# A change to a kernel

A Trainium2 kernel in Tile. Each change is traced through the code before it is run; then its result is given, and at the end why.

## The inputs

From the reference program:

~~~python
kernel_name = 'mk_adaln_ffn_d2_seqx_r2_0e5e32'
~~~

The reference program's inputs, by name, type and shape:

~~~text
x: float32 [32, 128, 1024]
itok_B_1_198: int32 [32]
itok_B_0_6: int32 [32]
L0_cond_weights: float32 [200, 128, 128]
L0_ffn_gate_w: float32 [64, 1024]
L0_ffn_wg: float32 [64, 1024, 384]
L0_ffn_wu: float32 [64, 1024, 384]
L0_ffn_wd: float32 [64, 384, 1024]
L1_cond_W: float32 [1024, 1024]
L1_cond_A: float32 [8, 16, 1024]
L1_cond_Bm: float32 [8, 1024, 16]
L1_cond_scalings: float32 [8]
L1_ffn_base_w: float32 [1024, 1024]
L1_ffn_base_b: float32 [1024]
L1_ffn_router_w: float32 [8, 1024]
L1_ffn_router_b: float32 [8]
L1_ffn_lora_A: float32 [8, 1024, 16]
L1_ffn_lora_B: float32 [8, 16, 1024]
~~~

## The kernel

This version passes the check below.

~~~python
from contextlib import ExitStack
import concourse.bass as bass
import concourse.tile as tile
from concourse import mybir
from concourse.masks import make_identity
from concourse._compat import with_exitstack
F32 = mybir.dt.float32
I32 = mybir.dt.int32
U32 = mybir.dt.uint32
AF = mybir.ActivationFunctionType
ALU = mybir.AluOpType
AX = mybir.AxisListType
PSUM = bass.MemoryType.PSUM
DRAM = bass.MemoryType.DRAM
P = 128
NB = 32
NT = NB * P
H = 1024
HC = H // P
E = 64
K = 8
I = 384
IC = I // P
CAP = 256
NJ = CAP // P
LOW = -3.0e38
LORA_SCALING = 2.0
E2 = 8
R = 16
GB = 4
NX = E2 * R + E2
NO = H + NX
BLOCKS = [(0, 388), (388, 776), (776, NO)]
PIECES = [(0, 126), (126, 320), (320, 512)]
BW = 388
NS = BLOCKS[1][1]
NA = NX + R
HH = HC // 2
KC = HC + 2
NQP = NB // 2
Q = 32
NQ = P // Q
W4 = H // NQ
@with_exitstack
def kernel_body(
    ctx: ExitStack,
    tc: tile.TileContext,
    x: bass.AP,
    cond: bass.AP,
    adapter: bass.AP,
    cond_w: bass.AP,
    x_q: bass.AP,
    gate_w: bass.AP,
    wg: bass.AP,
    wu: bass.AP,
    wd: bass.AP,
    WB: bass.AP,
    AT: bass.AP,
    scal: bass.AP,
    head_w: bass.AP,
    base_b: bass.AP,
    router_b: bass.AP,
    lora_B: bass.AP,
    out: bass.AP,
):
    nc = tc.nc
    dram = ctx.enter_context(tc.tile_pool(name="dram", bufs=1, space=DRAM))
    const = ctx.enter_context(tc.tile_pool(name="const", bufs=1))
    comb = ctx.enter_context(tc.tile_pool(name="comb", bufs=1))
    hbuf = dram.tile([NT + P, H], F32, name="hbuf")
    ybuf = dram.tile([NT + P, H], F32, name="ybuf")
    ranks = dram.tile([E, NB + 1, 2, P], F32, name="ranks")
    cwbuf = dram.tile([P, HC, NS], F32, name="cwbuf")
    ident = const.tile([P, P], F32, name="ident")
    make_identity(nc, ident)
    ones = const.tile([P, P], F32, name="ones")
    nc.gpsimd.memset(ones, 1.0)
    pcol = const.tile([P, 1], F32, name="pcol")
    nc.gpsimd.iota(
        pcol, pattern=[[0, 1]], base=0, channel_multiplier=1, allow_small_or_imprecise_dtypes=True
    )
    iota_t = const.tile([P, P], F32, name="iota_t")
    nc.gpsimd.iota(
        iota_t, pattern=[[1, P]], base=0, channel_multiplier=0, allow_small_or_imprecise_dtypes=True
    )
    row0 = const.tile([P, E], F32, name="row0")
    nc.gpsimd.iota(
        row0,
        pattern=[[NB + 1, E]],
        base=0,
        channel_multiplier=0,
        allow_small_or_imprecise_dtypes=True,
    )
    slotc = const.tile([P, NJ], F32, name="slotc")
    nc.gpsimd.iota(
        slotc,
        pattern=[[P, NJ]],
        base=0,
        channel_multiplier=1,
        allow_small_or_imprecise_dtypes=True,
    )
    quad = const.tile([P, 1], F32, name="quad")
    over = const.tile([P, NQ - 1], F32, name="over")
    for q in range(1, NQ):
        nc.vector.tensor_scalar(over[:, q - 1 : q], pcol, float(q * Q), None, ALU.is_ge)
    nc.vector.tensor_reduce(quad, over, AX.X, ALU.add)
    inquad = const.tile([P, 1], F32, name="inquad")
    nc.vector.tensor_scalar(inquad, quad, -float(Q), pcol, ALU.mult, ALU.add)
    mytok = const.tile([P, 1], F32, name="mytok")
    nc.vector.tensor_scalar(mytok, inquad, float(NQ), quad, ALU.mult, ALU.add)
    upon = const.tile([P, P], F32, name="upon")
    nc.vector.tensor_scalar(upon, iota_t, mytok, None, ALU.is_ge)
    order = const.tile([P, P], F32, name="order")
    nc.vector.tensor_scalar(order, iota_t, mytok, None, ALU.is_equal)
    qrow = const.tile([P, 1], F32, name="qrow")
    nc.vector.tensor_scalar(qrow, quad, float(P), None, ALU.mult)
    qmask = const.tile([P, NQ], F32, name="qmask")
    nc.vector.tensor_scalar(qmask, iota_t[:, 0:NQ], quad, None, ALU.is_equal)
    spread = const.tile([P, P], F32, name="spread")
    nc.gpsimd.iota(
        spread,
        pattern=[[0, NQ], [1, Q]],
        base=0,
        channel_multiplier=0,
        allow_small_or_imprecise_dtypes=True,
    )
    nc.vector.tensor_scalar(spread, spread, inquad, None, ALU.is_equal)
    cond_i = const.tile([P, NB], I32, name="cond_i")
    nc.sync.dma_start(cond_i, cond.to_broadcast([P, NB]))
    cond_rows = const.tile([P, NB], I32, name="cond_rows")
    nc.vector.tensor_scalar(cond_rows, cond_i, float(P), pcol, ALU.mult, ALU.add)
    adapter_i = const.tile([P, NB], I32, name="adapter_i")
    scal_bc = const.tile([P, E2], F32, name="scal_bc")
    adapter_rows = const.tile([P, NB], I32, name="adapter_rows")
    adapter_f = const.tile([P, NB], F32, name="adapter_f")
    smask = const.tile([P, NB, E2], F32, name="smask")
    own = const.tile([P, HC], F32, name="own")
    far = const.tile([P, 1], F32, name="far")
    rb_bc = const.tile([P, E2], F32, name="rb_bc")
    G_sb = comb.tile([P, NO], F32, name="G_sb")
    wpool = ctx.enter_context(ExitStack())
    wts = wpool.enter_context(tc.tile_pool(name="wts", bufs=2, side="right"))
    fpool = ctx.enter_context(ExitStack())
    fs = fpool.enter_context(tc.tile_pool(name="fs", bufs=1))
    pf = fpool.enter_context(tc.tile_pool(name="pf", bufs=1, space=PSUM))
    slot_tok = fs.tile([P, E * NJ], I32, name="slot_tok")
    slot_w = fs.tile([P, E * NJ], F32, name="slot_w")
    slot_row = fs.tile([P, E * NJ * NQ], I32, name="slot_row")
    upto = fs.tile([P, E, NB], F32, name="upto")
    def head_block(n):
        lo, hi = BLOCKS[n]
        hw = wts.tile([P, HC * BW], F32, name=f"hw_{n}", tag="wg")
        hw = hw[:, 0 : HC * (hi - lo)].rearrange("p (j o) -> p j o", j=HC)
        sync.dma_start(hw, head_w[:, lo:hi].rearrange("(j p) o -> p j o", p=P))
        return hw
    def left_block(u, k, tag):
        wb = wts.tile([P, 3, HC, P], F32, name=f"WB_{u}_{k}", tag=tag)
        sync.dma_start(wb, WB[:, 3 * k : 3 * k + 3, :, :])
        return [wb[:, d, :, :] for d in range(3)]
    def multiplied(n, d, hw, left, pool, tag, pe):
        w = BLOCKS[n][1] - BLOCKS[n][0]
        pcw = pool.tile([P, 512], F32, name=f"pcw_{n}_{d}", tag=tag)[:, 0:w]
        for j in range(HC):
            if j == HC // 2:
                yield
            pe.matmul(pcw, left[d][:, j, :], hw[:, j, :], start=(j == 0), stop=(j == HC - 1))
        yield pcw
    def kept(ins):
        tc.keep_in_program_order(ins)
        return ins
    class InOrder:
        def __init__(self, engine):
            self.engine = engine
        def __getattr__(self, name):
            op = getattr(self.engine, name)
            return lambda *args, **kw: kept(op(*args, **kw))
    dve, pe, act, pool, sync = (
        InOrder(e) for e in (nc.vector, nc.tensor, nc.scalar, nc.gpsimd, nc.sync)
    )
    def looked_up(es):
        n = len(es)
        u = es[0]
        some = upto[:, u : u + n, :]
        batch = fs.tile([P, n, NJ], F32, name=f"batch_{u}", tag="batch", bufs=3)
        rank = fs.tile([P, n, NJ], F32, name=f"rank_{u}", tag="rank", bufs=3)
        for j in range(NJ):
            past = fs.tile([P, n, NB], F32, name=f"past_{u}_{j}", tag="past")
            dve.tensor_scalar(past, some, slotc[:, j : j + 1], None, ALU.is_le)
            dve.tensor_reduce(batch[:, :, j], past, AX.X, ALU.add)
            dve.tensor_tensor(past, past, some, ALU.mult)
            dve.tensor_reduce(rank[:, :, j], past, AX.X, ALU.max)
            dve.tensor_scalar(
                rank[:, :, j], rank[:, :, j], -1.0, slotc[:, j : j + 1], ALU.mult, ALU.add
            )
        row = fs.tile([P, n, NJ], I32, name=f"row_{u}", tag="row", bufs=3)
        dve.tensor_tensor(
            row, batch, row0[:, u : u + n].unsqueeze(2).to_broadcast([P, n, NJ]), ALU.add
        )
        return {"u": u, "n": n, "batch": batch, "rank": rank, "row": row, "rk": None, "got": 0}
    def fetched(some, count):
        if some["rk"] is None:
            some["rk"] = fs.tile(
                [P, some["n"] * NJ, 2, P], F32, name=f"rkg_{some['u']}", tag="rkg"
            )
        for s in range(some["got"], some["got"] + count):
            kept(
                nc.gpsimd.indirect_dma_start(
                    out=some["rk"][:, s, :, :].rearrange("p i t -> p (i t)"),
                    out_offset=None,
                    in_=ranks.rearrange("e b i t -> (e b) (i t)"),
                    in_offset=bass.IndirectOffsetOnAxis(
                        ap=some["row"][:, s // NJ, s % NJ : s % NJ + 1], axis=0
                    ),
                )
            )
        some["got"] += count
    def found(some, lo, hi):
        u = some["u"] + lo
        n = (hi - lo) * NJ
        flat = some["batch"][:, lo:hi, :].rearrange("p e j -> p (e j)")
        rank = some["rank"][:, lo:hi, :].rearrange("p e j -> p (e j)")
        rk = some["rk"][:, lo * NJ : hi * NJ, :, :]
        hit = fs.tile([P, n, P], F32, name=f"hit_{u}", tag="hit")
        place = fs.tile([P, n], F32, name=f"place_{u}", tag="place")
        dve.tensor_tensor(
            hit, rk[:, :, 0, :], rank.unsqueeze(2).to_broadcast([P, n, P]), ALU.is_le
        )
        dve.tensor_reduce(place, hit, AX.X, ALU.add)
        yield
        dve.tensor_tensor(
            hit,
            iota_t.unsqueeze(1).to_broadcast([P, n, P]),
            place.unsqueeze(2).to_broadcast([P, n, P]),
            ALU.is_equal,
        )
        dve.tensor_tensor(hit, hit, rk[:, :, 1, :], ALU.mult)
        yield
        mine = slice(u * NJ, u * NJ + n)
        dve.tensor_reduce(slot_w[:, mine], hit, AX.X, ALU.add)
        empty = fs.tile([P, n], F32, name=f"empty_{u}", tag="empty")
        dve.tensor_scalar(empty, flat, float(NB), pcol, ALU.is_equal, ALU.mult)
        dve.tensor_tensor(place, place, empty, ALU.add)
        tok = fs.tile([P, n], F32, name=f"tok_{u}", tag="tok")
        dve.scalar_tensor_tensor(tok, flat, float(P), place, ALU.mult, ALU.add)
        quarter = fs.tile([P, n], F32, name=f"quarter_{u}", tag="quarter")
        dve.scalar_tensor_tensor(quarter, flat, float(NQ * P), place, ALU.mult, ALU.add)
        byq = fs.tile([P, n, NQ], F32, name=f"byq_{u}", tag="byq")
        dve.tensor_tensor(
            byq,
            quarter.unsqueeze(2).to_broadcast([P, n, NQ]),
            qmask.unsqueeze(1).to_broadcast([P, n, NQ]),
            ALU.mult,
        )
        dve.tensor_copy(slot_tok[:, mine], tok)
        some["byq"] = (u, n, byq)
    def rows_spread(some):
        u, n, byq = some["byq"]
        prow = pf.tile([P, 512], F32, name=f"prow_{u}", tag="prow")[:, 0 : n * NQ]
        pe.matmul(
            prow, spread, byq.rearrange("p s q -> p (s q)"), start=True, stop=True
        )
        some["prow"] = (slice(u * NJ * NQ, (u * NJ + n) * NQ), prow)
    def found_at_once(some, lo, hi):
        for _ in found(some, lo, hi):
            pass
    def placed(some):
        rows, prow = some["prow"]
        dve.tensor_scalar(slot_row[:, rows], prow, qrow, None, ALU.add)
    quarters = hbuf.rearrange("n (a w) -> (n a) w", a=NQ)
    def gathered(e):
        halves = []
        for j in range(NJ):
            xin = fs.tile([P, NQ, W4], F32, name=f"xin_{e}_{j}", tag="xin", bufs=4)
            for q in range(NQ):
                s = (e * NJ + j) * NQ + q
                kept(
                    nc.gpsimd.indirect_dma_start(
                        out=xin[:, q, :],
                        out_offset=None,
                        in_=quarters,
                        in_offset=bass.IndirectOffsetOnAxis(
                            ap=slot_row[:, s : s + 1], axis=0
                        ),
                    )
                )
            halves.append(xin)
        return halves
    ppool = ExitStack()
    pa_big = ppool.enter_context(tc.tile_pool(name="pa_big", bufs=4, space=PSUM))
    pa_sm = ppool.enter_context(tc.tile_pool(name="pa_sm", bufs=3, space=PSUM))
    with (
        tc.tile_pool(name="a1", bufs=1) as a1,
        tc.tile_pool(name="a6", bufs=6) as a6,
        tc.tile_pool(name="a2", bufs=2) as a2,
    ):
        xs, ws, hTs, hqs, plogs, tops, lefts_of, exs, masks, wts_of = ({} for _ in range(10))
        def loaded_batch(b):
            ws[b] = a6.tile([P, P], F32, name=f"w_{b}", tag="w_b")
            pool.indirect_dma_start(
                out=ws[b],
                out_offset=None,
                in_=cond_w,
                in_offset=bass.IndirectOffsetOnAxis(ap=cond_rows[:, b : b + 1], axis=0),
            )
            xs[b] = a6.tile([P, HC, P], F32, name=f"x_{b}", tag="x_q")
            queue = pool if 2 <= b < 6 else sync
            queue.dma_start(xs[b].rearrange("p j c -> p (j c)"), x_q[b])
        def carried(b):
            sync.dma_start(ybuf[b * P : (b + 1) * P, :], x[b])
        def mixed(b):
            hT = a2.tile([P, HC, P], F32, name=f"hT_{b}", tag="hT", bufs=4)
            x_b, w_b = xs.pop(b), ws.pop(b)
            for n in range(2):
                ph = pa_big.tile([P, HH, P], F32, name=f"ph_{b}_{n}", tag="big")
                for j in range(HH):
                    pe.matmul(ph[:, j, :], x_b[:, n * HH + j, :], w_b, start=True, stop=True)
                act.copy(hT[:, n * HH : (n + 1) * HH, :], ph)
            hTs[b] = hT
        def as_rows(b):
            hqs[b] = a2.tile([P, NQ, HC, Q], F32, name=f"hq_{b}", tag="hq", bufs=3)
            dve.transpose(
                hqs[b].rearrange("p b j c -> p j b c"),
                hTs[b].rearrange("p j (b i) -> p j b i", i=Q),
            )
        def stored(b):
            act.dma_start(
                hbuf[b * P : (b + 1) * P, :], hqs.pop(b).rearrange("p b j c -> p (b j c)")
            )
        def logits(b):
            g, t = divmod(b, GB)
            if t == 0:
                plogs[g] = pa_sm.tile([P, GB, E], F32, name=f"plog_{g}", tag="sm")
            hT = hTs[b]
            for j in range(HC):
                pe.matmul(
                    plogs[g][:, t, :],
                    hT[:, j, :],
                    gw_sb[:, j, :],
                    start=(j == 0),
                    stop=(j == HC - 1),
                )
        def topped(b):
            g, t = divmod(b, GB)
            if t == 0:
                tops[g] = a2.tile([P, GB, K], F32, name=f"top_{g}", tag="top")
                lefts_of[g] = a2.tile([P, GB, E], F32, name=f"left_{g}", tag="left")
            dve.max(tops[g][:, t, :], plogs[g][:, t, :])
            dve.match_replace(lefts_of[g][:, t, :], tops[g][:, t, :], plogs[g][:, t, :], LOW)
            if t == GB - 1:
                nmax = a2.tile([P, GB], F32, name=f"nmax_{g}", tag="nmax")
                dve.tensor_scalar(nmax, tops[g][:, :, 0], -1.0, None, ALU.mult)
                masks[g] = a2.tile([P, GB, E], F32, name=f"mask_{g}", tag="mask")
                dve.tensor_scalar(masks[g], lefts_of[g], LOW, None, ALU.is_equal)
                exs[g] = nmax
        def powers(g):
            nmax = exs[g]
            exs[g] = a2.tile([P, GB, E], F32, name=f"ex_{g}", tag="ex")
            for t in range(GB):
                act.activation(
                    exs[g][:, t, :], plogs[g][:, t, :], AF.Exp, bias=nmax[:, t : t + 1]
                )
        def weights_of(g):
            wt = a2.tile([P, GB, E], F32, name=f"wt_{g}", tag="wt")
            dve.tensor_tensor(wt, exs[g], masks[g], ALU.mult)
            wsum = a2.tile([P, GB], F32, name=f"wsum_{g}", tag="wsum")
            dve.tensor_reduce(wsum, wt, AX.X, ALU.add)
            rsum = a2.tile([P, GB], F32, name=f"rsum_{g}", tag="rsum")
            dve.reciprocal(rsum, wsum)
            dve.tensor_tensor(wt, wt, rsum.unsqueeze(2).to_broadcast([P, GB, E]), ALU.mult)
            wts_of[g] = wt
        def counted(g):
            mask, wt = masks[g], wts_of[g]
            pcnt = pf.tile([P, 512], F32, name=f"pcnt_{g}", tag="prow")
            pcnt = pcnt[:, 0 : GB * E].rearrange("p (t e) -> p t e", t=GB)
            pe.matmul(pcnt, ones, mask, start=True, stop=True)
            for t in range(GB):
                b = g * GB + t
                if b == 0:
                    dve.tensor_copy(upto[:, :, b], pcnt[:, t, :])
                else:
                    dve.tensor_tensor(upto[:, :, b], upto[:, :, b - 1], pcnt[:, t, :], ALU.add)
            for i in range(2):
                rk_sb = a2.tile([E, 2, 2, P], F32, name=f"rk_{g}_{i}", tag="rk")
                prk = pa_sm.tile([E, 2, 2, P], F32, name=f"prk_{g}_{i}", tag="sm")
                for t in range(2):
                    pe.matmul(prk[:, t, 0, :], mask[:, 2 * i + t, :], upon, start=True, stop=True)
                    pe.matmul(prk[:, t, 1, :], wt[:, 2 * i + t, :], order, start=True, stop=True)
                act.copy(rk_sb, prk)
                two = slice(g * GB + 2 * i, g * GB + 2 * i + 2)
                act.dma_start(ranks[:, two, :, :], rk_sb)
        def combined(n, d):
            lo, hi = BLOCKS[n]
            halves = multiplied(n, d, hws[n], lefts, pa_big, "big", pe)
            next(halves)
            yield
            pcw = next(halves)
            if d < HC:
                cw = fs.tile([P, BW], F32, name=f"cw_{n}_{d}", tag="cw", bufs=3)[:, 0 : hi - lo]
                act.copy(cw, pcw)
                act.dma_start(cwbuf[:, d, lo:hi], cw)
            else:
                act.copy(G_sb[:, lo:hi], pcw)
            yield
        loaded_batch(0)
        gw_sb = a1.tile([P, HC, E], F32, name="gw_sb")
        sync.dma_start(gw_sb.rearrange("p j e -> p (j e)"), gate_w)
        for b in range(1, 6):
            loaded_batch(b)
        zeros = a1.tile([P, 256], F32, name="zeros")
        dve.memset(zeros, 0.0)
        pad = a1.tile([E, 2, P], F32, name="pad")
        dve.memset(pad[:, 0, :], float(NT))
        dve.memset(pad[:, 1, :], 0.0)
        rest = [(0, d) for d in range(HC + 1)]
        copies = iter(range(NB))
        def some_rows():
            for _ in combined(*rest.pop(0)):
                pass
        for b in range(NB):
            mixed(b)
            if b >= 1:
                as_rows(b - 1)
                stored(b - 1)
            if b >= 2:
                logits(b - 2)
            if b >= 3:
                topped(b - 3)
            g, t = divmod(b - 7, GB)
            if t == 0 and g >= 0:
                powers(g)
                weights_of(g)
            elif t == 1 and g >= 0:
                counted(g)
            if b + 6 < NB:
                loaded_batch(b + 6)
            if b == 2:
                hws = {0: head_block(0)}
                lefts = left_block("a", 0, "wd")
            if b == 5:
                lefts += left_block("a", 1, "wd")
            if b == 9:
                lefts += left_block("a", 2, "wu")
            if b == 22:
                hws[1] = head_block(1)
            if b >= 10:
                carried(next(copies))
            if b in (8, 11, 14, 17, 20, 23, 26):
                some_rows()
            if b == 25:
                for buf in (hbuf, ybuf):
                    pool.dma_start(
                        buf[NT : NT + P, :].rearrange("p (n c) -> p n c", c=256),
                        zeros.unsqueeze(1).to_broadcast([P, H // 256, 256]),
                    )
                pool.dma_start(ranks[:, NB, :, :], pad)
        logits(NB - 2)
        counted(NB // GB - 2)
        as_rows(NB - 1)
        stored(NB - 1)
        topped(NB - 3)
        topped(NB - 2)
        some_rows()
        logits(NB - 1)
        topped(NB - 1)
        powers(NB // GB - 1)
        weights_of(NB // GB - 1)
        some_rows()
        counted(NB // GB - 1)
    part = {0: looked_up([0, 1, 2, 3])}
    fetched(part[0], 2 * NJ)
    nc.sync.dma_start(adapter_i, adapter.to_broadcast([P, NB]))
    nc.sync.dma_start(scal_bc, scal.to_broadcast([P, E2]))
    nc.sync.dma_start(rb_bc, router_b.to_broadcast([P, E2]))
    def batch_needs():
        dve.tensor_scalar(adapter_rows, adapter_i, float(P), pcol, ALU.mult, ALU.add)
        dve.tensor_copy(adapter_f, adapter_i)
        dve.tensor_tensor(
            smask,
            adapter_f.unsqueeze(2).to_broadcast([P, NB, E2]),
            iota_t[:, 0:E2].unsqueeze(1).to_broadcast([P, NB, E2]),
            ALU.is_equal,
        )
        dve.tensor_tensor(
            smask, smask, scal_bc.unsqueeze(1).to_broadcast([P, NB, E2]), ALU.mult
        )
        dve.tensor_scalar(own, iota_t[:, 0:HC], float(Q), inquad, ALU.mult, ALU.add)
        dve.tensor_scalar(far, quad, float(W4), None, ALU.mult)
        dve.tensor_scalar(own, own, far, None, ALU.add)
    with (
        tc.tile_pool(name="b1", bufs=1, reuse_waits="tile") as b1,
        tc.tile_pool(name="b2", bufs=2, reuse_waits="tile") as b2,
        ExitStack() as bpool,
    ):
        def columns(e, halves):
            xT = b2.tile([P, HC, CAP], F32, name=f"xT_{e}", tag="xT")
            for j in range(NJ):
                dve.transpose(
                    xT[:, :, j * P : (j + 1) * P].rearrange("p j (q r) -> p q j r", r=Q),
                    halves[j].rearrange("p q (j c) -> p q j c", c=Q),
                )
            return xT
        def loaded(e):
            wg_sb = wts.tile([P, HC * BW], F32, name=f"wg_{e}", tag="wg")
            queue = sync if e == 0 else nc.sync
            queue.dma_start(wg_sb[:, 0 : HC * I], wg[e])
            wg_sb = wg_sb[:, 0 : HC * I].rearrange("p (j i) -> p j i", j=HC)
            wu_sb = wts.tile([P, HC, I], F32, name=f"wu_{e}", tag="wu")
            queue.dma_start(wu_sb.rearrange("p j i -> p (j i)"), wu[e])
            if e == 0:
                for b in copies:
                    carried(b)
            wd_sb = wts.tile([P, IC, H], F32, name=f"wd_{e}", tag="wd")
            queue.dma_start(wd_sb.rearrange("p i h -> p (i h)"), wd[e])
            return wg_sb, wu_sb, wd_sb
        def weight_sums(e, wg_sb, wu_sb, right):
            b11, b21 = wg_sb[:, 0:HH, :], wg_sb[:, HH:HC, :]
            b12, b22 = wu_sb[:, 0:HH, :], wu_sb[:, HH:HC, :]
            t1, t2, t4 = (
                b1.tile([P, HH, I], F32, name=f"t{k}_{e}", tag=f"t{k}") for k in (1, 2, 4)
            )
            right.update({1: b11, 2: b21, 3: b22, 4: t4, 5: t1, 6: t2, 7: b12})
            yield dve.tensor_tensor(t1, b12, b11, ALU.subtract)
            yield dve.tensor_tensor(b12, b22, b12, ALU.subtract)
            yield dve.tensor_tensor(t2, b22, t1, ALU.subtract)
            yield dve.tensor_tensor(t4, b21, t2, ALU.subtract)
        def token_sums(e, xT, left):
            a11, a12 = xT[:, 0:HH, 0:P], xT[:, HH:HC, 0:P]
            a21, a22 = xT[:, 0:HH, P:CAP], xT[:, HH:HC, P:CAP]
            s1, s2, s4 = (
                b1.tile([P, HH, P], F32, name=f"s{k}_{e}", tag=f"s{k}") for k in (1, 2, 4)
            )
            left.update({1: a11, 2: a12, 3: s4, 4: a22, 5: s1, 6: s2, 7: a21})
            yield dve.tensor_tensor(s1, a21, a22, ALU.add)
            yield dve.tensor_tensor(a21, a11, a21, ALU.subtract)
            yield dve.tensor_tensor(s2, s1, a11, ALU.subtract)
            yield dve.tensor_tensor(s4, a12, s2, ALU.subtract)
        def product(into, k, left, right, js=range(HH), start=False, stop=False):
            for j in js:
                pe.matmul(
                    into,
                    left[k][:, j, :],
                    right[k][:, j, :],
                    start=(start and j == 0),
                    stop=(stop and j == HH - 1),
                    skip_group_check=True,
                )
        def bank(e, tag, width, bufs=1):
            return pb.tile([P, 512], F32, name=f"p{tag}_{e}", tag=tag, bufs=bufs)[:, 0:width]
        def kept_copy(e, name, src, width=I):
            out = b1.tile([P, width], F32, name=f"{name}_{e}", tag=name)
            act.copy(out, src)
            return out
        def sigmoid(e, name, gate):
            h = b1.tile([P, I], F32, name=f"{name}_{e}", tag=name)
            act.activation(h, gate, AF.Sigmoid)
            return h
        def added(one, other):
            dve.tensor_tensor(one, one, other, ALU.add)
            return one
        def weighed(e, j, h, up):
            s = e * NJ + j
            dve.scalar_tensor_tensor(h, h, slot_w[:, s : s + 1], up, ALU.mult, ALU.mult)
        def gated(e, x, p1, left, right, tokens, weights, downs):
            v = bank(e, "v", I)
            product(v, 5, left, right, start=True)
            p5 = kept_copy(e, "p5", v)
            late = e == 0
            for _ in range(0 if late else 2):
                next(weights, None)
            for _ in downs:
                pass
            product(x, 6, left, right)
            u2 = kept_copy(e, "u2", x)
            y = bank(e, "y", I)
            product(y, 2, left, right, start=True, stop=True)
            gate1 = added(p1, y)
            product(x, 7, left, right)
            u3 = kept_copy(e, "u3", x)
            h1 = sigmoid(e, "h1", gate1)
            next(tokens, None)
            if e == 0:
                rows_spread(part[0])
                placed(part[0])
            dve.tensor_tensor(h1, h1, gate1, ALU.mult)
            up2 = added(u3, p5)
            product(v, 3, left, right, stop=True)
            up1 = added(u2, v)
            weighed(e, 0, h1, up1)
            searched(e)
            product(x, 4, left, right, stop=True)
            h2 = sigmoid(e, "h2", x)
            gate2 = kept_copy(e, "gate2", x)
            dve.tensor_tensor(h2, h2, gate2, ALU.mult)
            weighed(e, 1, h2, up2)
            next(tokens, None)
            next(tokens, None)
            for _ in range(3 if late else 0 if e in find or e in look else 1):
                next(weights, None)
            return h1, h2
        def turned(e, j, h):
            pt = pb.tile([P, 4, P], F32, name=f"pth_{e}_{j}", tag="pth")
            for i in range(IC):
                pe.transpose(pt[:, i, :], h[:, i * P : (i + 1) * P], ident)
            hT = b1.tile([P, IC + j, P], F32, name=f"hT{j}_{e}", tag=f"hT{j}")
            act.copy(hT[:, 0:IC, :], pt[:, 0:IC, :])
            return hT
        def down_sums(e, wd_sb, right):
            b11, b12 = wd_sb[:, 0, 0:512], wd_sb[:, 0, 512:H]
            b21, b22 = wd_sb[:, 1, 0:512], wd_sb[:, 1, 512:H]
            t1, t2, t4 = (
                b1.tile([P, 512], F32, name=f"td{k}_{e}", tag=f"td{k}") for k in (1, 2, 4)
            )
            right.update({1: b11, 2: b21, 3: b22, 4: t4, 5: t1, 6: t2, 7: b12})
            yield dve.tensor_tensor(t1, b12, b11, ALU.subtract)
            yield dve.tensor_tensor(t2, b22, t1, ALU.subtract)
            yield dve.tensor_tensor(b12, b22, b12, ALU.subtract)
            yield dve.tensor_tensor(t4, b21, t2, ALU.subtract)
        def down(e, h, wd_sb, right, following, tokens, weights):
            def term(into, left, cols, start=False, stop=False):
                pe.matmul(into, left, cols, start=start, stop=stop, skip_group_check=True)
            third = [wd_sb[:, 2, 0:512], wd_sb[:, 2, 512:H]]
            hT0 = turned(e, 0, h[0])
            x1 = q1 = None
            if following is not None:
                x1 = bank(e + 1, "x", I, bufs=3)
                product(x1, 1, *following, range(0, HH // 2), start=True)
            x = bank(f"{e}d", "x", 512, bufs=3)
            term(x, hT0[:, 0, :], right[1], start=True)
            p1 = kept_copy(e, "p1d", x, 512)
            if following is not None:
                product(x1, 1, *following, range(HH // 2, HH))
            if e in place:
                rows_spread(part[place[e]])
            hT1 = turned(e, 1, h[1])
            if following is not None:
                q1 = kept_copy(e + 1, "p1", x1)
            s1, s2, s4 = (
                b1.tile([P, P], F32, name=f"sd{k}_{e}", tag=f"sd{k}") for k in (1, 2, 4)
            )
            dve.tensor_tensor(s1, hT1[:, 0, :], hT1[:, 1, :], ALU.add)
            dve.tensor_tensor(s2, s1, hT0[:, 0, :], ALU.subtract)
            dve.tensor_tensor(
                hT1[:, 0:4:3, :], hT0[:, 0:3:2, :], hT1[:, 0:3:2, :], ALU.subtract
            )
            dve.tensor_tensor(s4, hT0[:, 1, :], s2, ALU.subtract)
            if e in place:
                placed(part[place[e]])
            next(tokens, None)
            for _ in weights:
                pass
            o = [b2.tile([P, H], F32, name=f"o_{e}_{j}", tag=f"o{j}", bufs=1) for j in range(NJ)]
            y = bank(f"{e}d", "y", 512)
            term(y, hT0[:, 1, :], right[2], start=True)
            v = bank(f"{e}d", "v", 512)
            term(v, hT1[:, 2, :], third[1], start=True)
            term(x, s2, right[6])
            u2 = kept_copy(e, "u2d", x, 512)
            term(v, s1, right[5])
            p5 = kept_copy(e, "p5d", v, 512)
            term(y, hT0[:, 2, :], third[0], stop=True)
            term(x, hT1[:, 0, :], right[7])
            u3 = kept_copy(e, "u3d", x, 512)
            dve.tensor_tensor(o[0][:, 0:512], p1, y, ALU.add)
            term(v, s4, right[3])
            term(v, hT1[:, 3, :], third[1], stop=True)
            dve.tensor_tensor(o[1][:, 512:H], u3, p5, ALU.add)
            term(x, hT1[:, 1, :], right[4])
            term(x, hT1[:, 2, :], third[0], stop=True)
            dve.tensor_tensor(o[0][:, 512:H], u2, v, ALU.add)
            act.copy(o[1][:, 0:512], x)
            return x1, q1, o
        fetch, find, place, look = {}, {}, {}, {}
        for k in range(1, E // 4):
            for e, count in ((4 * k - 8, 4), (4 * k - 7, 4)):
                if k > 1:
                    fetch.setdefault(e, []).append((k, count))
            for e in (4 * k - 5, 4 * k - 4, 4 * k - 3):
                find.setdefault(max(e, 0), []).append(k)
            place[4 * k - 3] = k
            if k > 1:
                look[max(4 * k - 10, 0)] = k
        search = {}
        def searched(e):
            for k in find.get(e, ()):
                if k not in search:
                    search[k] = found(part[k], 0, 4)
                next(search[k], None)
            if e in look:
                part[look[e]] = looked_up(list(range(4 * look[e], 4 * look[e] + 4)))
        mine = loaded(0)
        left, right = {}, {}
        for d in range(HC + 1):
            step = combined(1, d)
            next(step)
            if d == 1:
                batch_needs()
            elif d == 2:
                found_at_once(part[0], 0, 1)
                rows_spread(part[0])
                placed(part[0])
                xin = gathered(0)
            elif d == 3:
                fetched(part[0], 2 * NJ)
                found_at_once(part[0], 1, 2)
                rows_spread(part[0])
                for _ in weight_sums(0, *mine[:2], right):
                    pass
                placed(part[0])
                halves = gathered(1)
                xT = columns(0, xin)
                for _ in token_sums(0, xT, left):
                    pass
            next(step)
        ppool.close()
        pb = bpool.enter_context(tc.tile_pool(name="pb", bufs=1, space=PSUM, reuse_waits="tile"))
        x1 = bank(0, "x", I, bufs=3)
        product(x1, 1, left, right, start=True)
        p1 = kept_copy(0, "p1", x1)
        found_at_once(part[0], 2, 4)
        part[1] = looked_up([4, 5, 6, 7])
        fetched(part[1], 4 * NJ)
        for e in range(E):
            wd_sb = mine[2]
            following = ({}, {})
            tokens = weights = iter(())
            if e + 1 < E:
                mine = loaded(e + 1)
                xT = columns(e + 1, halves)
                tokens = token_sums(e + 1, xT, following[0])
                weights = weight_sums(e + 1, *mine[:2], following[1])
            if 0 < e < E - 2:
                halves = gathered(e + 2)
            downs = {}
            h = gated(e, x1, p1, left, right, tokens, weights, down_sums(e, wd_sb, downs))
            if e == 0:
                halves = gathered(e + 2)
            left, right = following
            x1, p1, o = down(e, h, wd_sb, downs, following if e + 1 < E else None, tokens, weights)
            for j in range(NJ):
                s = e * NJ + j
                kept(
                    nc.gpsimd.indirect_dma_start(
                        out=ybuf,
                        out_offset=bass.IndirectOffsetOnAxis(ap=slot_tok[:, s : s + 1], axis=0),
                        in_=o[j],
                        in_offset=None,
                        compute_op=ALU.add,
                    )
                )
                if j == 0:
                    for k, count in fetch.get(e, ()):
                        fetched(part[k], count)
    fpool.close()
    c1 = ctx.enter_context(tc.tile_pool(name="c1", bufs=1, reuse_waits="tile"))
    c2 = ctx.enter_context(tc.tile_pool(name="c2", bufs=2, reuse_waits="tile"))
    pc_p = ctx.enter_context(tc.tile_pool(name="pc_p", bufs=4, space=PSUM, reuse_waits="tile"))
    pc_x = ctx.enter_context(tc.tile_pool(name="pc_x", bufs=1, space=PSUM, reuse_waits="tile"))
    pc_t = ctx.enter_context(tc.tile_pool(name="pc_t", bufs=2, space=PSUM, reuse_waits="tile"))
    X0 = c1.tile([P, KC, 2 * P], F32, name="X_0", tag="X")
    chan = c1.tile([P, 2, 512], F32, name="chan")
    BM = c1.tile([P, KC, 2, 512], F32, name="BM")
    pxw = [c1.tile([P, HC, NA], F32, name=f"pxw_{i}") for i in range(2)]
    step = c1.tile([P, HC], F32, name="step")
    dve.tensor_scalar(step, iota_t[:, 0:HC], float(P), None, ALU.mult)
    dve.tensor_tensor(
        chan.rearrange("p n (k c) -> p (n k) c", c=P),
        iota_t.unsqueeze(1).to_broadcast([P, HC, P]),
        step.unsqueeze(2).to_broadcast([P, HC, P]),
        ALU.add,
    )
    t1, t2, t4 = (c1.tile([P, KC // 2, 512], F32, name=f"ts{k}") for k in (1, 2, 4))
    def rows_of(k):
        return BM.rearrange("p (c k) n w -> p k c n w", k=2)[:, k]
    def map_sums(lo, hi):
        b11, b12 = rows_of(0)[:, :, 0, lo:hi], rows_of(0)[:, :, 1, lo:hi]
        b21, b22 = rows_of(1)[:, :, 0, lo:hi], rows_of(1)[:, :, 1, lo:hi]
        yield dve.tensor_tensor(t1[:, :, lo:hi], b12, b11, ALU.subtract)
        dve.tensor_tensor(t2[:, :, lo:hi], b22, t1[:, :, lo:hi], ALU.subtract)
        dve.tensor_tensor(b12, b22, b12, ALU.subtract)
        yield dve.tensor_tensor(t4[:, :, lo:hi], b21, t2[:, :, lo:hi], ALU.subtract)
    right = {
        1: rows_of(0)[:, :, 0, :],
        2: rows_of(1)[:, :, 0, :],
        3: rows_of(1)[:, :, 1, :],
        4: t4,
        5: t1,
        6: t2,
        7: rows_of(0)[:, :, 1, :],
    }
    def with_ones(d, lo, hi, src):
        dve.scalar_tensor_tensor(
            BM[:, d, :, lo:hi], chan[:, :, lo:hi], own[:, d : d + 1], src, ALU.is_equal, ALU.add
        )
    def loaded_x1(q, side):
        rows = ybuf[q * 2 * P : (q + 1) * 2 * P, :]
        xq = side.tile([P, 2 * NQ, W4], F32, name=f"xq_{q}", tag="xq", bufs=1)
        for a in range(NQ):
            nc.sync.dma_start(
                xq[a * Q : (a + 1) * Q, :, :],
                rows[:, a * W4 : (a + 1) * W4].rearrange("(q r) w -> r q w", r=Q),
            )
        return xq
    def own_maps(q):
        ab = c2.tile([P, 2, HC * R], F32, name=f"ab_{q}", tag="ab")
        for t in range(2):
            b = 2 * q + t
            pool.indirect_dma_start(
                out=ab[:, t, :],
                out_offset=None,
                in_=AT,
                in_offset=bass.IndirectOffsetOnAxis(ap=adapter_rows[:, b : b + 1], axis=0),
            )
        return ab
    def turned_x1(q, xq, side):
        X = X0 if q == 0 else side.tile([P, KC, 2 * P], F32, name=f"X_{q}", tag="X", bufs=1)
        for t in range(2):
            dve.transpose(
                X[:, 0:HC, t * P : (t + 1) * P].rearrange("p j (q r) -> p q j r", r=Q),
                xq[:, t * NQ : (t + 1) * NQ, :].rearrange("p q (j c) -> p q j c", c=Q),
            )
        return X
    def inner(q, X, ab):
        px = pc_x.tile([P, 2, NA], F32, name=f"px_{q}", tag="px")
        for t in range(2):
            act.copy(
                pxw[t][:, :, NX:NA], ab[:, t, :].rearrange("p (j r) -> p j r", j=HC)
            )
            for j in range(HC):
                pe.matmul(
                    px[:, t, :],
                    X[:, j, t * P : (t + 1) * P],
                    pxw[t][:, j, :],
                    start=(j == 0),
                    stop=(j == HC - 1),
                )
        pxs = c2.tile([P, 2, NX], F32, name=f"pxs_{q}", tag="pxs")
        act.copy(pxs, px[:, :, 0:NX])
        xm = c2.tile([P, 2, E2, R], F32, name=f"xm_{q}", tag="xm")
        dve.tensor_tensor(
            xm,
            px[:, :, NX:NA].unsqueeze(2).to_broadcast([P, 2, E2, R]),
            smask[:, 2 * q : 2 * q + 2, :].unsqueeze(3).to_broadcast([P, 2, E2, R]),
            ALU.mult,
        )
        return pxs, xm
    def turned_in(q, X, chunk, m):
        pt = pc_t.tile([P, 2, P], F32, name=f"pt_{q}_{chunk}", tag="pt")
        for t in range(2):
            pe.transpose(pt[:, t, :], m[:, t].rearrange("p e r -> p (e r)"), ident)
        act.copy(X[:, chunk, :], pt.rearrange("p t c -> p (t c)"))
    def corrected(q, X, pxs):
        pg = pc_x.tile([P, 2, NX], F32, name=f"pg_{q}", tag="pg")
        for t in range(2):
            pe.matmul(
                pg[:, t, :],
                X[:, HC + 1, t * P : (t + 1) * P],
                G_sb[:, 0:NX],
                start=True,
                stop=True,
            )
        return pg
    def routed(q, pxs, pg):
        dve.tensor_tensor(pxs, pxs, pg, ALU.add)
        lg = c2.tile([P, 2, E2], F32, name=f"lg_{q}", tag="lg")
        dve.tensor_tensor(
            lg, pxs[:, :, E2 * R : NX], rb_bc.unsqueeze(1).to_broadcast([P, 2, E2]), ALU.add
        )
        nmax = c2.tile([P, 2], F32, name=f"nmaxc_{q}", tag="nmaxc")
        dve.tensor_reduce(nmax, lg, AX.X, ALU.max, negate=True)
        ex = c2.tile([P, 2, E2], F32, name=f"exc_{q}", tag="exc")
        top = c2.tile([P, 2, 8], F32, name=f"topc_{q}", tag="topc")
        idx = c2.tile([P, 2, 8], U32, name=f"idxc_{q}", tag="idxc")
        for t in range(2):
            act.activation(ex[:, t, :], lg[:, t, :], AF.Exp, bias=nmax[:, t : t + 1])
        for t in range(2):
            dve.max(top[:, t, :], ex[:, t, :])
            dve.max_index(idx[:, t, :], top[:, t, :], ex[:, t, :])
        idxf = c2.tile([P, 2, 2], F32, name=f"idxfc_{q}", tag="idxfc")
        dve.tensor_copy(idxf, idx[:, :, 0:2])
        tsum = c2.tile([P, 2], F32, name=f"tsumc_{q}", tag="tsumc")
        dve.tensor_reduce(tsum, top[:, :, 0:2], AX.X, ALU.add)
        rtop = c2.tile([P, 2], F32, name=f"rtopc_{q}", tag="rtopc")
        dve.reciprocal(rtop, tsum)
        gv = c2.tile([P, 2, 2], F32, name=f"gv_{q}", tag="gv")
        dve.scalar_tensor_tensor(
            gv,
            top[:, :, 0:2],
            LORA_SCALING,
            rtop.unsqueeze(2).to_broadcast([P, 2, 2]),
            ALU.mult,
            ALU.mult,
        )
        pick = c2.tile([P, 2, 2, E2], F32, name=f"pick_{q}", tag="pick")
        for t in range(2):
            dve.tensor_tensor(
                pick[:, t],
                iota_t[:, 0:E2].unsqueeze(1).to_broadcast([P, 2, E2]),
                idxf[:, t, :].unsqueeze(2).to_broadcast([P, 2, E2]),
                ALU.is_equal,
            )
        dve.tensor_tensor(
            pick, pick, gv.unsqueeze(3).to_broadcast([P, 2, 2, E2]), ALU.mult
        )
        gate = c2.tile([P, 2, E2], F32, name=f"gate_{q}", tag="gate")
        dve.tensor_tensor(gate, pick[:, :, 0, :], pick[:, :, 1, :], ALU.add)
        mid = c2.tile([P, 2, E2, R], F32, name=f"mid_{q}", tag="mid")
        dve.tensor_tensor(
            mid,
            pxs[:, :, 0 : E2 * R].rearrange("p t (e r) -> p t e r", e=E2),
            gate.unsqueeze(3).to_broadcast([P, 2, E2, R]),
            ALU.mult,
        )
        return mid
    def token_sums2(q, X):
        A = X.rearrange("p (c k) t -> p k c t", k=2)
        a11, a12 = A[:, 0, :, 0:P], A[:, 1, :, 0:P]
        a21, a22 = A[:, 0, :, P : 2 * P], A[:, 1, :, P : 2 * P]
        s1, s2, s4 = (
            c1.tile([P, KC // 2, P], F32, name=f"ss{k}_{q}", tag=f"ss{k}") for k in (1, 2, 4)
        )
        dve.tensor_tensor(s1, a21, a22, ALU.add)
        dve.tensor_tensor(s2, s1, a11, ALU.subtract)
        dve.tensor_tensor(a21, a11, a21, ALU.subtract)
        dve.tensor_tensor(s4, a12, s2, ALU.subtract)
        return {1: a11, 2: a12, 3: s4, 4: a22, 5: s1, 6: s2, 7: a21}
    at = NX
    for lo, hi in PIECES[0:2]:
        for n in range(2):
            sync.dma_start(BM[:, 0:HC, n, lo:hi], cwbuf[:, :, at : at + hi - lo])
            at += hi - lo
    hw = head_block(2)
    lefts = left_block("b", 0, "wu")
    sync.dma_start(BM[:, HC, :, :].rearrange("p n c -> p (n c)"), lora_B)
    lefts += left_block("b", 1, "wd")
    for i in range(2):
        sync.dma_start(pxw[i][:, :, 0:NX], cwbuf[:, :, 0:NX])
    lefts += left_block("b", 2, "wd")
    xq = loaded_x1(0, c1)
    ab = own_maps(0)
    first = PIECES[2][0]
    at = NX
    for lo, hi in PIECES[0:2]:
        dve.tensor_copy(
            BM[:, HC + 1, :, lo:hi],
            G_sb[:, at : at + 2 * (hi - lo)].rearrange("p (n c) -> p n c", n=2),
        )
        at += 2 * (hi - lo)
    for c in range(HC):
        with_ones(c, 0, first, BM[:, c, :, 0:first])
    for _ in map_sums(0, first):
        pass
    for d in range(HC + 1):
        _, pcw = multiplied(2, d, hw, lefts, pc_p, "pp", pe)
        pcw = pcw.rearrange("p (n c) -> p n c", n=2)
        if d < HC:
            with_ones(d, first, 512, pcw)
        else:
            act.copy(BM[:, HC + 1, :, first:512], pcw)
        if d == 3:
            X = turned_x1(0, xq, c1)
        elif d == 4:
            pxs, xm = inner(0, X, ab)
            ab = own_maps(1)
        elif d == 5:
            turned_in(0, X, HC + 1, xm)
        elif d == 6:
            mid = routed(0, pxs, corrected(0, X, pxs))
        elif d == 7:
            turned_in(0, X, HC, mid)
    sums = map_sums(first, 512)
    next(sums)
    left = token_sums2(0, X)
    next(sums)
    wpool.close()
    c3 = ctx.enter_context(tc.tile_pool(name="c3", bufs=1, side="right", reuse_waits="tile"))
    bias = c3.tile([P, 2, 512], F32, name="bias")
    nc.sync.dma_start(bias.rearrange("p n c -> p (n c)"), base_b.to_broadcast([P, H]))
    dve.tensor_tensor(bias[:, 1, :], bias[:, 1, :], bias[:, 0, :], ALU.subtract)
    xq = loaded_x1(1, c3)
    for q in range(NQP):
        u = f"c{q}"
        more = q + 1 < NQP
        side = (c1, c3)[(q + 1) % 2]
        def product2(k):
            bank = pc_p.tile([P, 512], F32, name=f"pr_{u}_{k}", tag="pp")
            for c in range(KC // 2):
                pe.matmul(
                    bank, left[k][:, c, :], right[k][:, c, :], start=(c == 0), stop=(c == KC // 2 - 1)
                )
            return bank
        def summed(name, one, other, out=None):
            if out is None:
                out = c3.tile([P, 512], F32, name=f"{name}_{u}", tag=name)
            dve.tensor_tensor(out, one, other, ALU.add)
            return out
        o = [c3.tile([P, H], F32, name=f"out{t}_{u}", tag=f"out{t}", bufs=2) for t in range(2)]
        rows = [slice((2 * q + t) * P, (2 * q + t + 1) * P) for t in range(2)]
        if more:
            X = turned_x1(q + 1, xq, side)
        if q + 2 < NQP:
            xq = loaded_x1(q + 2, (c1, c3)[q % 2])
        p1 = summed("p1c", product2(1), bias[:, 0, :])
        u2 = summed("u2c", p1, product2(6))
        if more:
            pxs, xm = inner(q + 1, X, ab)
        if q + 2 < NQP:
            ab = own_maps(q + 2)
        p5 = summed("p5c", product2(5), bias[:, 1, :])
        u4 = summed("u4c", u2, p5)
        if more:
            turned_in(q + 1, X, HC + 1, xm)
        u3 = summed("u3c", u2, product2(7))
        summed("c22", u3, p5, o[1][:, 512:H])
        if more:
            mid = routed(q + 1, pxs, corrected(q + 1, X, pxs))
        summed("c11", p1, product2(2), o[0][:, 0:512])
        summed("c12", u4, product2(3), o[0][:, 512:H])
        nc.sync.dma_start(out[rows[0], :], o[0])
        if more:
            turned_in(q + 1, X, HC, mid)
        p4 = product2(4)
        if more:
            left = token_sums2(q + 1, X)
        summed("c21", u3, p4, o[1][:, 0:512])
        nc.sync.dma_start(out[rows[1], :], o[1])
def kernel(
    x,
    itok_B_1_198,
    itok_B_0_6,
    L0_cond_weights,
    L0_ffn_gate_w,
    L0_ffn_wg,
    L0_ffn_wu,
    L0_ffn_wd,
    L1_cond_W,
    L1_cond_A,
    L1_cond_Bm,
    L1_cond_scalings,
    L1_ffn_base_w,
    L1_ffn_base_b,
    L1_ffn_router_w,
    L1_ffn_router_b,
    L1_ffn_lora_A,
    L1_ffn_lora_B,
):
    import numpy as np
    import concourse.bacc as bacc
    from concourse.bass_utils import run_bass_kernel_spmd
    a = np.asarray
    base = a(L1_ffn_base_w).T
    head = np.concatenate(
        [a(L1_ffn_lora_A).transpose(1, 0, 2).reshape(H, E2 * R), a(L1_ffn_router_w).T]
        + [base[:, n * 512 + lo : n * 512 + hi] for lo, hi in PIECES for n in range(2)],
        axis=1,
    )
    def by_quarter(v):
        return v.reshape(NQ, HC, Q, -1).transpose(0, 2, 1, 3).reshape(P, HC, -1)
    lefts = np.concatenate(
        [
            a(L1_cond_W).reshape(HC, P, NQ, HC, Q).transpose(1, 3, 0, 2, 4).reshape(P, HC, HC, P),
            a(L1_cond_Bm).transpose(1, 0, 2).reshape(HC, P, 1, P).transpose(1, 2, 0, 3),
        ],
        axis=1,
    )
    ins = {
        "x": a(x),
        "cond": a(itok_B_1_198).reshape(1, NB),
        "adapter": a(itok_B_0_6).reshape(1, NB),
        "cond_w": a(L0_cond_weights).reshape(-1, Q, NQ).transpose(0, 2, 1).reshape(-1, P),
        "x_q": a(x).reshape(NB, P, NQ, HC, Q).transpose(0, 1, 3, 2, 4).reshape(NB, P, H),
        "gate_w": by_quarter(a(L0_ffn_gate_w).T).reshape(P, -1),
        "wg": np.stack([by_quarter(v) for v in a(L0_ffn_wg)]).reshape(E, P, -1),
        "wu": np.stack([by_quarter(v) for v in a(L0_ffn_wu)]).reshape(E, P, -1),
        "wd": a(L0_ffn_wd).reshape(E, IC, P, H).transpose(0, 2, 1, 3).reshape(E, P, -1),
        "WB": lefts,
        "AT": np.stack([by_quarter(v.T) for v in a(L1_cond_A)]).reshape(E2 * P, -1),
        "scal": a(L1_cond_scalings).reshape(1, -1),
        "head_w": head,
        "base_b": a(L1_ffn_base_b).reshape(1, H),
        "router_b": a(L1_ffn_router_b).reshape(1, E2),
        "lora_B": a(L1_ffn_lora_B).reshape(-1, H),
    }
    nc = bacc.Bacc("TRN2", target_bir_lowering=False, num_devices=1)
    arrays, args = {}, []
    for name, v in ins.items():
        v = np.ascontiguousarray(v)
        arrays[f"in_{name}"] = v
        args.append(
            nc.dram_tensor(
                f"in_{name}", v.shape, mybir.dt.from_np(v.dtype), kind="ExternalInput"
            ).ap()
        )
    args.append(nc.dram_tensor("out_y", (NT, H), F32, kind="ExternalOutput").ap())
    with tile.TileContext(nc) as tc:
        kernel_body(tc, *args)
    r = run_bass_kernel_spmd(nc, [arrays], core_ids=[0])
    return r.results[0]["out_y"].reshape(NB, P, H)
~~~

## The check

Each version is built for the chip and then run in the instruction-level simulator with its race detector on. The run must end, and the outputs must be finite and agree with the reference within bounds. A version can fail by a data race, a semaphore race, a deadlock, NaN or inf, wrong values, a read of memory that it has not written, or a refusal by the build. The simulator fills memory that was never written with NaN and refuses most reads of bytes that still belong to an earlier tile. Tile gives a tile its slot at its first write; tiles of one tag take their slots in the order in which the code first writes them, while other ready work may be reordered; a deadlock over slots is found when the kernel is built.

## Change 1, to the kernel above

~~~diff
--- before.py
+++ after.py
@@ -305,8 +305,8 @@
             xs[b] = a6.tile([P, HC, P], F32, name=f"x_{b}", tag="x_q")
             queue = pool if 2 <= b < 6 else sync
             queue.dma_start(xs[b].rearrange("p j c -> p (j c)"), x_q[b])
-        def carried(b):
-            sync.dma_start(ybuf[b * P : (b + 1) * P, :], x[b])
+        def carried(b, queue):
+            queue.dma_start(ybuf[b * P : (b + 1) * P, :], x[b])
         def mixed(b):
             hT = a2.tile([P, HC, P], F32, name=f"hT_{b}", tag="hT", bufs=4)
             x_b, w_b = xs.pop(b), ws.pop(b)
@@ -443,7 +443,7 @@
             if b == 22:
                 hws[1] = head_block(1)
             if b >= 10:
-                carried(next(copies))
+                carried(next(copies), sync)
             if b in (8, 11, 14, 17, 20, 23, 26):
                 some_rows()
             if b == 25:
@@ -501,14 +501,13 @@
             return xT
         def loaded(e):
             wg_sb = wts.tile([P, HC * BW], F32, name=f"wg_{e}", tag="wg")
-            queue = sync if e == 0 else nc.sync
+            queue = act if e == 0 else nc.sync
             queue.dma_start(wg_sb[:, 0 : HC * I], wg[e])
             wg_sb = wg_sb[:, 0 : HC * I].rearrange("p (j i) -> p j i", j=HC)
             wu_sb = wts.tile([P, HC, I], F32, name=f"wu_{e}", tag="wu")
             queue.dma_start(wu_sb.rearrange("p j i -> p (j i)"), wu[e])
             if e == 0:
-                for b in copies:
-                    carried(b)
+                queue = sync
             wd_sb = wts.tile([P, IC, H], F32, name=f"wd_{e}", tag="wd")
             queue.dma_start(wd_sb.rearrange("p i h -> p (i h)"), wd[e])
             return wg_sb, wu_sb, wd_sb
@@ -569,6 +568,9 @@
                 next(weights, None)
             for _ in downs:
                 pass
+            if e == 0:
+                placed(part[0])
+                stepped(e)
             product(x, 6, left, right)
             u2 = kept_copy(e, "u2", x)
             y = bank(e, "y", I)
@@ -578,9 +580,6 @@
             u3 = kept_copy(e, "u3", x)
             h1 = sigmoid(e, "h1", gate1)
             next(tokens, None)
-            if e == 0:
-                rows_spread(part[0])
-                placed(part[0])
             dve.tensor_tensor(h1, h1, gate1, ALU.mult)
             up2 = added(u3, p5)
             product(v, 3, left, right, stop=True)
@@ -680,11 +679,14 @@
             if k > 1:
                 look[max(4 * k - 10, 0)] = k
         search = {}
-        def searched(e):
+        def stepped(e):
             for k in find.get(e, ()):
                 if k not in search:
                     search[k] = found(part[k], 0, 4)
                 next(search[k], None)
+        def searched(e):
+            if e > 0:
+                stepped(e)
             if e in look:
                 part[look[e]] = looked_up(list(range(4 * look[e], 4 * look[e] + 4)))
         mine = loaded(0)
@@ -696,27 +698,32 @@
                 batch_needs()
             elif d == 2:
                 found_at_once(part[0], 0, 1)
+            elif d == 3:
+                found_at_once(part[0], 1, 2)
+            next(step)
+            if d in (2, 3):
                 rows_spread(part[0])
                 placed(part[0])
+            if d == 2:
                 xin = gathered(0)
+                fetched(part[0], 2 * NJ)
             elif d == 3:
-                fetched(part[0], 2 * NJ)
-                found_at_once(part[0], 1, 2)
-                rows_spread(part[0])
+                halves = gathered(1)
                 for _ in weight_sums(0, *mine[:2], right):
                     pass
-                placed(part[0])
-                halves = gathered(1)
                 xT = columns(0, xin)
                 for _ in token_sums(0, xT, left):
                     pass
-            next(step)
+            if d > 1:
+                for _, b in zip(range(2), copies):
+                    carried(b, act)
         ppool.close()
         pb = bpool.enter_context(tc.tile_pool(name="pb", bufs=1, space=PSUM, reuse_waits="tile"))
         x1 = bank(0, "x", I, bufs=3)
         product(x1, 1, left, right, start=True)
         p1 = kept_copy(0, "p1", x1)
         found_at_once(part[0], 2, 4)
+        rows_spread(part[0])
         part[1] = looked_up([4, 5, 6, 7])
         fetched(part[1], 4 * NJ)
         for e in range(E):
~~~

### Trace

1. The hunks in order.
- H1: `carried` takes a `queue`; it writes `ybuf` rows of batch b from `x[b]`.
- H2: the first loop passes `sync`, as before.
- H3: `wg_0` and `wu_0` (tags `wg`, `wu`, pool `wts`, bufs 2) load from `act`; `wd_0` stays on `sync`; the drain of `copies` leaves `loaded`.
- H4, H5: in `gated(0)`, `placed(part[0])` moves up, `stepped(0)` is added there, `rows_spread` leaves.
- H6: `stepped` is split from `searched` and is skipped there for e = 0.
- H7: in the `d` loop `rows_spread`, `placed`, `gathered`, `fetched` and the sums move after `next(step)`; the second `fetched` moves from d = 3 to d = 2; `carried(b, act)` is added; `rows_spread(part[0])` follows `found_at_once(part[0], 2, 4)` (PSUM tag `prow`, bufs 1).

2. Are all 32 batches still carried? The first loop runs `carried(next(copies), sync)` for b = 10..31: 22 calls, batches 0..21. Ten remain. `zip(range(2), copies)` draws from `range(2)` first, so the third draw stops without taking a batch. d = 2 carries 22, 23; d = 3 carries 24, 25; d = 4: 26, 27; d = 5: 28, 29; d = 6: 30, 31; d = 7, 8 find the iterator empty. All rows are written, and all are traced before the first `compute_op=ALU.add` scatter into `ybuf`, a `dram.tile` that Tile tracks. The copy is fp32 to fp32, DRAM to DRAM, with no cast or accumulate; the Trainium skill, DMA: Bandwidth & Descriptors, states that plain DMAs may be issued from ACT as from SP. The count closes at 32.

3. Slots for the loads now on `act`. Tag `wg`: `hw_0` (b = 2), `hw_1` (b = 22), then `wg_0`. With two slots `wg_0` needs the slot of `hw_0`. Its readers are the matmuls of `combined(0, d)`: seven `some_rows()` in the loop and two after it give d = 0..8, all traced before `loaded(0)`. Tag `wu`: `WB_a_2`, then `wu_0`, which takes the free second slot. Tag `wd`: `WB_a_0`, `WB_a_1`, then `wd_0`, which waits for `combined(1, 0..2)` to finish reading `lefts[0..2]`.

4. Can the `wg_0` load block ACT in a cycle? ACT holds it before the `act.copy(cw, pcw)` of `combined(1, ·)`. For its slot it waits only on PE matmuls of `combined(0, 8)`, which depend on earlier ACT copies for `big` slots, all ahead of it in ACT's order. No cycle forms. `wd_0` is the one load that waits on later-traced work: matmuls of `combined(1, 2)`, which need `pcw` slots freed by ACT copies. On ACT that wait would stand ahead of those copies; the line `if e == 0: queue = sync` keeps it on SP. Behind it on SP come the loads of `loaded(1)`, which nothing in `combined(1, 0..2)` needs. `hw_1` was issued on SP earlier.

5. `rkg_0` has 4·2 = 8 rows, tag `rkg`, one slot. `fetched(part[0], 2 * NJ)` before the block writes s = 0..3, `got` = 4. At d = 2 `found(…, 0, 1)` reads rows 0:2; the moved `fetched` then writes s = 4..7, indexed by `row[:, 2:4, :]`, written in `looked_up([0, 1, 2, 3])`. At d = 3 `found(…, 1, 2)` reads rows 2:4, from the first fetch. `found(…, 2, 4)` reads rows 4:8, written at d = 2. Each read has its writer earlier, and the total stays 8.

6. `byq` and `prow` in the loop. d = 2: `byq_0` (n = 2) is written, the second half of `combined(1, 2)` runs, then `rows_spread` writes `prow_0[:, 0:8]` with `start=True, stop=True` and `placed` writes `slot_row[:, 0:8]`. `gathered(0)` reads s = 0..7. d = 3: `byq_1` needs the single `byq` slot, freed by the `prow_0` matmul traced at d = 2; `prow_1` needs the bank freed by `placed` at d = 2; `slot_row[:, 8:16]` is written, and `gathered(1)` reads s = 8..15. Tag `xin` has 4 slots: two for e = 0, two for e = 1; `columns(0, xin)` follows and needs no new one. `pcw` sits in `pa_big`, and its group is closed by `next(step)` before the `prow` matmul.

7. Order in d = 3: `weight_sums(0, …)` reads `wg_0` and `wu_0`, rewrites `b12` in place, then `columns` and `token_sums`. Both loads depend on nothing later (step 4). The DVE work is the same set as before, and `left` and `right` are filled before `product(x1, 1, left, right, start=True)`.

8. The new `rows_spread(part[0])` after the loop. `found(…, 2, 4)` sets u = 2, n = 4; the matmul writes `prow_2[:, 0:16]`, rows slice 16:32. `prow_2` now stays live until `placed(part[0])` in `gated(0)`. Does another `prow` tile get written in between? The next `rows_spread` is in `down(e)` for `e in place`; `place` holds 4k − 3 = 1, 5, …, 57, so the first is e = 1. None intervenes. The bank belongs to `pf`, outside `ppool`, so the PSUM count is unchanged: `prow` 1, `x` 3, `v`, `y`, `pth` 1 each, 7 of 8 banks. `placed` reads PSUM as its one tensor input, with `qrow` a pointer scalar, as before. `gathered(2)` after `gated(0)` reads s = 16..23 and `gathered(3)` at e = 1 reads 24..31, both after the write.

9. `placed` uses `part[0]["prow"]`; `stepped(0)` works on another dictionary. `find` for k = 1 has e = −1, 0, 1, mapped to 0, 0, 1: `find[0] = [1, 1]`, `find[1] = [1]`. `stepped(0)` makes `search[1]` and advances it twice; `searched(0)` skips it; `searched(1)` runs the third segment, which sets `byq` before `down(1)` spreads it. The count of three advances is kept. `look` keys are 4k − 10 for k ≥ 2; k = 2 gives max(−2, 0) = 0, and `if e in look` still runs for e = 0, so `part[2]` exists before `fetch[0]` uses it after the first scatter.

10. Can the earlier `stepped(0)` stall DVE in a cycle? It needs `rkg_4`, filled by `fetched(part[1], 4 * NJ)` on Pool, whose slot is released by the reads of `found(…, 2, 4)`; `hit_4` and `place_4` take single slots whose earlier tiles were last read there too. The `row` tile of `part[1]` comes from DVE work traced earlier. On Pool, `gathered(2)` is issued after these fetches. Every dependency points backwards in trace order. `byq_4` is first written at e = 1, long after the `prow_2` matmul. DVE only waits longer.

11. No tile is added or enlarged in SBUF; no explicit semaphore or wait is removed, since the removed blocks are Tile-traced operations that reappear elsewhere. How the builder assigns DMA semaphores on the ACT queue is not printed.

12. Weighing: no certain fault is found. The riskiest new access is the `wg_0` load on the in-order ACT queue waiting for the slot of `hw_0`, closed by the last `some_rows()` traced before `loaded(0)` and by `queue = sync` for `wd_0`. Next is the longer life of `prow_2`, closed by `place[4 * k - 3] = k`. A build-time deadlock over slots is the remaining possibility. The forecast is a pass.

Verdict before the run: it passes the check (chance of passing: 88 in 100).

### Result

The version passed the check.

## Why change 1 passed

A near version produced NaN or inf:

~~~text
NonfiniteError: ybuf_64 has 32768 nan elements, 50%
~~~

From that version to this one:

~~~diff
--- before.py
+++ after.py
@@ -716,5 +716,5 @@
                     pass
             if d > 1:
-                for b in [b for b, _ in zip(copies, range(2))]:
+                for _, b in zip(range(2), copies):
                     carried(b, act)
         ppool.close()
~~~

The change removes `for b in copies: carried(b)` from `loaded(0)`. The ten batches 22..31 left after the first loop's 22 calls now depend on `for _, b in zip(range(2), copies)`. The rule comes from the code: `zip` draws from its arguments left to right and stops at the first empty one. With `range(2)` first, the third draw ends the loop before `copies` is touched. d = 2..6 therefore carry two batches each, and all 32 batches of `ybuf` are written before the scatter-adds.

The near version has `zip(copies, range(2))`. Its third draw takes a batch from `copies`, finds `range(2)` empty and drops that batch. d = 2 carries 22, 23 and loses 24; d = 3 carries 25, 26 and loses 27; d = 4 carries 28, 29 and loses 30; d = 5 carries 31. The lost rows keep the simulator's NaN fill, and adding to NaN leaves NaN.

The message counts 32768 NaN elements as 50%, so the access covers 65536. That fits one DMA of `loaded_x1`: 256 rows by `W4` = 256 columns, with one batch (128 × 256 = 32768) unwritten. The reader is likely q = 12, batches 24 and 25; the message does not name it. On a chip those rows would lack `x[b]` (not run).

The trace in hindsight. One side claim, in step 4, is false; it did not bear on the result. Step 2 decided the case: it ran `zip(range(2), copies)` by hand and reached 22 + 10 = 32 batches, the line on which the near version failed. Step 12 ranked the `wg_0` load on ACT as the riskiest place and left that line out. The pass settles the slot deadlock that step 12 left open, and the unprinted semaphore assignment noted in step 11, for the build and the simulator. Step 4 is wrong that `wd_0` on ACT would wait ahead of the copies it needs: `pa_big` has `bufs=4`, so the three `pcw` tiles of `combined(1, 0..2)` take slots freed by ACT copies traced before `loaded(0)`. Step 12 leans on the same claim when it credits `queue = sync`. A version with `wd_0` on ACT is not run.

To carry over. When a change spreads the drain of a shared iterator of loads or copies over several loop trips, run every draw by hand, the stopping draw of `zip` included, and confirm that each index is issued once before its rows are read or accumulated into.
